# Group-norm weight preparation for the first layer: wider stacked 1x1 weights, statistics buffering, and the lead-in schedule of loads

A Trainium2 kernel in Tile, reviewed for correctness before it was run.

## The reference

~~~python
import numpy as np
import jax
import jax.numpy as jnp
def _softmax(x, axis=-1):
    return jax.nn.softmax(x, axis=axis)
def _gelu(x):
    return jax.nn.gelu(x, approximate=True)
def _silu(x):
    return jax.nn.silu(x)
def _sigmoid(x):
    return jax.nn.sigmoid(x)
def _layernorm(x, axis=-1, eps=1e-5):
    m = jnp.mean(x, axis=axis, keepdims=True)
    v = jnp.var(x, axis=axis, keepdims=True)
    return (x - m) / jnp.sqrt(v + eps)
def _scatter_add(tgt, idx, src, axis=0):
    return tgt.at[idx].add(src)
def _segment_sum(src, seg, n):
    return jax.ops.segment_sum(src, seg, n)
kernel_name = 'mk_conv_preact_d2_conv_nchw256_27b024'
def setup_inputs(seed: int = 0):
    np.random.seed(seed)
    _w = jnp.asarray
    def _rec_inputs():
        import jax
        import jax.numpy as jnp
        _gk = jax.random.key(seed)
        x = 7.22e-05 + 1 * jax.random.normal(jax.random.fold_in(_gk, 1), (8, 256, 64, 64), jnp.float32)
        return x
    x = _rec_inputs()
    def _L0_conv_setup():
        import jax, jax.numpy as jnp
        import numpy as np
        B, C_IN, H, W = (8, 256, 64, 64)
        REL, OUT, SHARE, K = (32, 256, 8, 3)
        G = OUT // SHARE
        MID = REL * (K * K + 1)
        WOUT = K * K * OUT // SHARE
        EPS = 1e-05
        def _conv1x1(x, w, b=None):
            y = jnp.einsum('bchw,oc->bohw', x, w)
            if b is not None:
                y = y + b[None, :, None, None]
            return y
        def _bn(x, g, b, m, v):
            scale = g / jnp.sqrt(v + EPS)
            return x * scale[None, :, None, None] + (b - m * scale)[None, :, None, None]
        def _unfold3(xp):
            h, w = (xp.shape[2] - 2, xp.shape[3] - 2)
            return jnp.stack([xp[:, :, i:i + h, j:j + w] for i in range(K) for j in range(K)], axis=2)
        key = jax.random.key(seed)
        ks = jax.random.split(key, 24)
        n = lambda k, sh, s=0.05: jax.random.normal(k, sh, jnp.float32) * s
        u = lambda k, sh: jax.random.uniform(k, sh, jnp.float32, 0.5, 1.5)
        return {'x': jax.random.normal(ks[0], (B, C_IN, H, W), jnp.float32), 'w1': n(ks[1], (REL, C_IN)), 'b1': n(ks[2], (REL,)), 'w2': n(ks[3], (REL, C_IN)), 'b2': n(ks[4], (REL,)), 'w3': n(ks[5], (OUT, C_IN)), 'b3': n(ks[6], (OUT,)), 'bn1_g': u(ks[7], (MID,)), 'bn1_b': n(ks[8], (MID,)), 'bn1_m': n(ks[9], (MID,)), 'bn1_v': u(ks[10], (MID,)), 'cw1': n(ks[11], (G, MID)), 'bn2_g': u(ks[12], (G,)), 'bn2_b': n(ks[13], (G,)), 'bn2_m': n(ks[14], (G,)), 'bn2_v': u(ks[15], (G,)), 'cw2': n(ks[16], (WOUT, G)), 'cb2': n(ks[17], (WOUT,))}
    _L0_conv_all = _L0_conv_setup()
    _L0_conv_in = {k: v for k, v in _L0_conv_all.items() if k in ('w1', 'b1', 'w2', 'b2', 'w3', 'b3', 'bn1_g', 'bn1_b', 'bn1_m', 'bn1_v', 'cw1', 'bn2_g', 'bn2_b', 'bn2_m', 'bn2_v', 'cw2', 'cb2', )}
    del _L0_conv_all
    def _L1_conv_setup():
        import jax, jax.numpy as jnp
        import numpy as np
        C = 256
        HEAD = 4
        HD = C // HEAD
        KA = 7
        KC = 3
        PAD = (1 * (KA - 1) + 1) // 2
        B, H, W = (2, 48, 48)
        def _position(h, w):
            loc_w = jnp.tile(jnp.linspace(-1.0, 1.0, w)[None, :], (h, 1))
            loc_h = jnp.tile(jnp.linspace(-1.0, 1.0, h)[:, None], (1, w))
            return jnp.stack([loc_w, loc_h], 0)
        def _unfold(x, k):
            h = x.shape[-2] - k + 1
            w = x.shape[-1] - k + 1
            return jnp.stack([x[..., i:i + h, j:j + w] for i in range(k) for j in range(k)], axis=-3)
        def _dwconv(x, wgt):
            return jax.lax.conv_general_dilated(x, wgt, window_strides=(1, 1), padding=[(1, 1), (1, 1)], dimension_numbers=('NCHW', 'OIHW', 'NCHW'), feature_group_count=x.shape[1])
        def _shift_kernels():
            k = np.zeros((KC * KC, KC, KC), dtype=np.float32)
            for i in range(KC * KC):
                k[i, i // KC, i % KC] = 1.0
            return k[np.arange(C) % (KC * KC)][:, None]
        def _c1x1(x, wgt, bias):
            return jnp.einsum('oc,bchw->bohw', wgt, x) + bias[None, :, None, None]
        key = jax.random.key(seed)
        ks = jax.random.split(key, 12)
        s = C ** (-0.5)
        base = jnp.asarray(_shift_kernels())
        return {'x': jax.random.normal(ks[0], (B, C, H, W), jnp.float32), 'Wq': jax.random.normal(ks[1], (C, C), jnp.float32) * s, 'bq': jax.random.normal(ks[2], (C,), jnp.float32) * 0.01, 'Wk': jax.random.normal(ks[3], (C, C), jnp.float32) * s, 'bk': jax.random.normal(ks[4], (C,), jnp.float32) * 0.01, 'Wv': jax.random.normal(ks[5], (C, C), jnp.float32) * s, 'bv': jax.random.normal(ks[6], (C,), jnp.float32) * 0.01, 'Wp': jax.random.normal(ks[7], (HD, 2), jnp.float32) * 0.5, 'bp': jax.random.normal(ks[8], (HD,), jnp.float32) * 0.01, 'Wfc': jax.random.normal(ks[9], (C * KC * KC, C), jnp.float32) * s, 'w1': base + 0.01 * jax.random.normal(ks[10], (C, 1, KC, KC), jnp.float32), 'w2': base + 0.01 * jax.random.normal(ks[11], (C, 1, KC, KC), jnp.float32), 'rate1': jnp.asarray(0.5, jnp.float32), 'rate2': jnp.asarray(0.5, jnp.float32)}
    _L1_conv_all = _L1_conv_setup()
    _L1_conv_in = {k: v for k, v in _L1_conv_all.items() if k in ('Wq', 'bq', 'Wk', 'bk', 'Wv', 'bv', 'Wp', 'bp', 'Wfc', 'w1', 'w2', 'rate1', 'rate2', )}
    del _L1_conv_all
    return {
        "x": x,
        "L0_conv_w1": _L0_conv_in["w1"],
        "L0_conv_b1": _L0_conv_in["b1"],
        "L0_conv_w2": _L0_conv_in["w2"],
        "L0_conv_b2": _L0_conv_in["b2"],
        "L0_conv_w3": _L0_conv_in["w3"],
        "L0_conv_b3": _L0_conv_in["b3"],
        "L0_conv_bn1_g": _L0_conv_in["bn1_g"],
        "L0_conv_bn1_b": _L0_conv_in["bn1_b"],
        "L0_conv_bn1_m": _L0_conv_in["bn1_m"],
        "L0_conv_bn1_v": _L0_conv_in["bn1_v"],
        "L0_conv_cw1": _L0_conv_in["cw1"],
        "L0_conv_bn2_g": _L0_conv_in["bn2_g"],
        "L0_conv_bn2_b": _L0_conv_in["bn2_b"],
        "L0_conv_bn2_m": _L0_conv_in["bn2_m"],
        "L0_conv_bn2_v": _L0_conv_in["bn2_v"],
        "L0_conv_cw2": _L0_conv_in["cw2"],
        "L0_conv_cb2": _L0_conv_in["cb2"],
        "L1_conv_Wq": _L1_conv_in["Wq"],
        "L1_conv_bq": _L1_conv_in["bq"],
        "L1_conv_Wk": _L1_conv_in["Wk"],
        "L1_conv_bk": _L1_conv_in["bk"],
        "L1_conv_Wv": _L1_conv_in["Wv"],
        "L1_conv_bv": _L1_conv_in["bv"],
        "L1_conv_Wp": _L1_conv_in["Wp"],
        "L1_conv_bp": _L1_conv_in["bp"],
        "L1_conv_Wfc": _L1_conv_in["Wfc"],
        "L1_conv_w1": _L1_conv_in["w1"],
        "L1_conv_w2": _L1_conv_in["w2"],
        "L1_conv_rate1": _L1_conv_in["rate1"],
        "L1_conv_rate2": _L1_conv_in["rate2"],
    }
def reference(x, L0_conv_w1, L0_conv_b1, L0_conv_w2, L0_conv_b2, L0_conv_w3, L0_conv_b3, L0_conv_bn1_g, L0_conv_bn1_b, L0_conv_bn1_m, L0_conv_bn1_v, L0_conv_cw1, L0_conv_bn2_g, L0_conv_bn2_b, L0_conv_bn2_m, L0_conv_bn2_v, L0_conv_cw2, L0_conv_cb2, L1_conv_Wq, L1_conv_bq, L1_conv_Wk, L1_conv_bk, L1_conv_Wv, L1_conv_bv, L1_conv_Wp, L1_conv_bp, L1_conv_Wfc, L1_conv_w1, L1_conv_w2, L1_conv_rate1, L1_conv_rate2):
    import jax
    import jax.numpy as jnp
    def _L0_conv_ref(x, w1, b1, w2, b2, w3, b3, bn1_g, bn1_b, bn1_m, bn1_v, cw1, bn2_g, bn2_b, bn2_m, bn2_v, cw2, cb2):
        import jax, jax.numpy as jnp
        import numpy as np
        B, C_IN, H, W = (8, 256, 64, 64)
        REL, OUT, SHARE, K = (32, 256, 8, 3)
        G = OUT // SHARE
        MID = REL * (K * K + 1)
        WOUT = K * K * OUT // SHARE
        EPS = 1e-05
        def _conv1x1(x, w, b=None):
            y = jnp.einsum('bchw,oc->bohw', x, w)
            if b is not None:
                y = y + b[None, :, None, None]
            return y
        def _bn(x, g, b, m, v):
            scale = g / jnp.sqrt(v + EPS)
            return x * scale[None, :, None, None] + (b - m * scale)[None, :, None, None]
        def _unfold3(xp):
            h, w = (xp.shape[2] - 2, xp.shape[3] - 2)
            return jnp.stack([xp[:, :, i:i + h, j:j + w] for i in range(K) for j in range(K)], axis=2)
        x1 = _conv1x1(x, w1, b1)
        x2 = _conv1x1(x, w2, b2)
        x3 = _conv1x1(x, w3, b3)
        x2p = jnp.pad(x2, ((0, 0), (0, 0), (1, 1), (1, 1)), mode='reflect')
        x2u = _unfold3(x2p).reshape(B, REL * K * K, H, W)
        h = jnp.concatenate([x1, x2u], axis=1)
        h = jax.nn.relu(_bn(h, bn1_g, bn1_b, bn1_m, bn1_v))
        h = _conv1x1(h, cw1)
        h = jax.nn.relu(_bn(h, bn2_g, bn2_b, bn2_m, bn2_v))
        w = _conv1x1(h, cw2, cb2)
        w = w.reshape(B, G, K * K, H, W)
        x3p = jnp.pad(x3, ((0, 0), (0, 0), (1, 1), (1, 1)))
        x3u = _unfold3(x3p).reshape(B, G, SHARE, K * K, H, W)
        out = jnp.einsum('bgskhw,bgkhw->bgshw', x3u, w).reshape(B, OUT, H, W)
        return out
    def _L1_conv_ref(x, Wq, bq, Wk, bk, Wv, bv, Wp, bp, Wfc, w1, w2, rate1, rate2):
        import jax, jax.numpy as jnp
        import numpy as np
        C = 256
        HEAD = 4
        HD = C // HEAD
        KA = 7
        KC = 3
        PAD = (1 * (KA - 1) + 1) // 2
        B, H, W = (2, 48, 48)
        def _position(h, w):
            loc_w = jnp.tile(jnp.linspace(-1.0, 1.0, w)[None, :], (h, 1))
            loc_h = jnp.tile(jnp.linspace(-1.0, 1.0, h)[:, None], (1, w))
            return jnp.stack([loc_w, loc_h], 0)
        def _unfold(x, k):
            h = x.shape[-2] - k + 1
            w = x.shape[-1] - k + 1
            return jnp.stack([x[..., i:i + h, j:j + w] for i in range(k) for j in range(k)], axis=-3)
        def _dwconv(x, wgt):
            return jax.lax.conv_general_dilated(x, wgt, window_strides=(1, 1), padding=[(1, 1), (1, 1)], dimension_numbers=('NCHW', 'OIHW', 'NCHW'), feature_group_count=x.shape[1])
        def _shift_kernels():
            k = np.zeros((KC * KC, KC, KC), dtype=np.float32)
            for i in range(KC * KC):
                k[i, i // KC, i % KC] = 1.0
            return k[np.arange(C) % (KC * KC)][:, None]
        def _c1x1(x, wgt, bias):
            return jnp.einsum('oc,bchw->bohw', wgt, x) + bias[None, :, None, None]
        b, c, h, w = x.shape
        n = h * w
        kk = KA * KA
        pe = jnp.einsum('dc,chw->dhw', Wp, _position(h, w)) + bp[:, None, None]
        q = (_c1x1(x, Wq, bq) * HD ** (-0.5)).reshape(b * HEAD, HD, n)
        k = _c1x1(x, Wk, bk).reshape(b * HEAD, HD, h, w)
        v = _c1x1(x, Wv, bv).reshape(b * HEAD, HD, h, w)
        rpad = ((0, 0), (0, 0), (PAD, PAD), (PAD, PAD))
        uk = _unfold(jnp.pad(k, rpad, mode='reflect'), KA).reshape(b * HEAD, HD, kk, n)
        uv = _unfold(jnp.pad(v, rpad, mode='reflect'), KA).reshape(b * HEAD, HD, kk, n)
        upe = _unfold(jnp.pad(pe, rpad[1:], mode='reflect'), KA).reshape(HD, kk, n)
        att = jnp.einsum('bdn,bdkn->bnk', q, uk + upe[None])
        att = jax.nn.softmax(att, axis=-1)
        out_att = jnp.einsum('bnk,bdkn->bdn', att, uv).reshape(b, c, h, w)
        kc2 = KC * KC
        wts = jnp.einsum('oc,bchw->bohw', Wfc, x).reshape(b, C, kc2, h, w)
        wts = jax.nn.softmax(wts, axis=2)
        xr = jnp.broadcast_to(x[:, None], (b, kc2, c, h, w)).reshape(b * kc2, c, h, w)
        hid = jax.nn.relu(_dwconv(xr, w1))
        oc = _dwconv(hid, w2).reshape(b, kc2, C, h, w)
        out_conv = jnp.sum(oc * wts.transpose(0, 2, 1, 3, 4), axis=1)
        return rate1 * out_att + rate2 * out_conv
    def _gn(v, G=32, eps=1e-5):
        B_, C_, H_, W_ = v.shape
        g = v.reshape(B_, G, C_ // G, H_, W_)
        m = jnp.mean(g, axis=(2, 3, 4), keepdims=True)
        s = jnp.var(g, axis=(2, 3, 4), keepdims=True)
        return ((g - m) / jnp.sqrt(s + eps)).reshape(v.shape)
    def _ln_c(v, eps=1e-6):
        m = jnp.mean(v, axis=1, keepdims=True)
        s = jnp.var(v, axis=1, keepdims=True)
        return (v - m) / jnp.sqrt(s + eps)
    def _ln_t(v, eps=1e-5):
        m = jnp.mean(v, axis=-1, keepdims=True)
        s = jnp.var(v, axis=-1, keepdims=True)
        return (v - m) / jnp.sqrt(s + eps)
    def _to_tokens(v):
        B_, C_, H_, W_ = v.shape
        return v.reshape(B_, C_, H_ * W_).transpose(0, 2, 1)
    def _from_tokens(t, like):
        B_, C_, H_, W_ = like.shape
        return t.transpose(0, 2, 1).reshape(B_, C_, H_, W_)
    x = x + _L0_conv_ref(_gn(x), L0_conv_w1, L0_conv_b1, L0_conv_w2, L0_conv_b2, L0_conv_w3, L0_conv_b3, L0_conv_bn1_g, L0_conv_bn1_b, L0_conv_bn1_m, L0_conv_bn1_v, L0_conv_cw1, L0_conv_bn2_g, L0_conv_bn2_b, L0_conv_bn2_m, L0_conv_bn2_v, L0_conv_cw2, L0_conv_cb2)
    x = x + _L1_conv_ref(_gn(x), L1_conv_Wq, L1_conv_bq, L1_conv_Wk, L1_conv_bk, L1_conv_Wv, L1_conv_bv, L1_conv_Wp, L1_conv_bp, L1_conv_Wfc, L1_conv_w1, L1_conv_w2, L1_conv_rate1, L1_conv_rate2)
    return x
~~~

## The kernel before

This version passed the check below.

Parts that the change does not touch are left out, as marked.

~~~python
from contextlib import ExitStack
import numpy as np
import concourse.bass as bass
import concourse.tile as tile
from concourse import mybir
from concourse.masks import make_identity
from concourse._compat import with_exitstack
F32 = mybir.dt.float32
BF16 = mybir.dt.bfloat16
AF = mybir.ActivationFunctionType
ALU = mybir.AluOpType
AX = mybir.AxisListType
PSUM = bass.MemoryType.PSUM
DRAM = bass.MemoryType.DRAM
P = 128
C = 256
NCT = C // P
H = W = 64
HW = H * W
R = 8
BAND = R * W
NB = H // R
GN_EPS = 1e-5
BN_EPS = 1e-5
REL = 32
KK = 9
NQR = P // REL
SR = R // NQR
SHARE = C // REL
PIECE = SR * W
RUN = (SR - 1) * (W + 2) + W
HALF = P // 2
HP = W + 2
HR = R + 2
HEADS = 4
HD = C // HEADS
KA = 7
PAD = KA // 2
WP = W + 2 * PAD
TQ = 8
NT = W // TQ
NQ = TQ * TQ
RP = R + 2 * PAD
KW = TQ + 2 * PAD
NKEY = KW * KW
CHUNK = R * KW
NPROB = 2 * CHUNK
NEG = -1.0e30
TABLES = "natural_log_exp_and_others"
AHEAD = NB + 4
AHEAD0 = AHEAD + NB + 1
STEPS = NCT * NT // 2
TAPS = (((0, 1), (2,)), ((3,), (4,)), ((5,), (6,)), ((7,), (8,))), tuple(((k, k + 1, k + 2), ()) for k in (0, 3, 6))
TAPS_AT = (-1, 1, 3, 5), (0, 2, 4)
PRODUCTS_AT = ((1, 2, 4), (1, 2), (1, 2), (1, 2)), ((7, 14, 10), (9, 17, 13), (12, 20, 16))
CB3, CBQ, CBK, CBP, CWP0, CWP1, CW1, CW2, CBV = 0, 1, 2, 3, 4, 5, 6, 15, 24
NCHAN = 25
PG, PB, PM, PV, PB21, PG2, PB2, PM2, PV2, PCB2 = 0, 3, 6, 9, 12, 13, 14, 15, 16, 17
NPAR = 26
RLOC, RR1, RR2 = 0, WP, WP + 1
NROW = WP + 2
def taps(first, last, i, j):
    r0, r1 = max(first, 1 - i), min(last, H + 1 - i)
    return r0, r1, max(0, 1 - j), min(W, W + 1 - j)
@with_exitstack
def conv_layers_kernel(ctx: ExitStack, tc: tile.TileContext, ins: dict, out: bass.AP):
    nc = tc.nc
    x_in = ins["x"]
    B = x_in.shape[0]
    const = ctx.enter_context(tc.tile_pool(name="const", bufs=1))
    def x_tile(use, b, i):
        bufs = {"xs": 1, "xc": 2, "xr": 2}[use]
        return w0.tile([P, NCT, BAND], F32, tag=use, name=f"{use}_{b}_{i}", bufs=bufs)
# ... lines 74 to 76 left out
            out=t, in_=x_in[b].rearrange("(t p) n -> p t n", p=P)[:, :, i * BAND : (i + 1) * BAND]
        )
        return t
    late = []
    def load(name, shape, src=None, now=True):
        t = const.tile(shape, F32, name=f"c_{name}")
        late.append(lambda: nc.scalar.dma_start(out=t, in_=ins[name] if src is None else src))
        if now:
            late.pop()()
        return t
    nc.scalar.preload_act_table_set(TABLES)
    gmat = load("gmat", [P, P])
    par = load("par", [P, NPAR])
    chan = load("chan", [P, NCT, NCHAN], ins["chan"].rearrange("(t p) n -> p t n", p=P))
    rowp = load("rowp", [P, NROW], ins["rowp"].partition_broadcast(P))
    w12 = load("w12", [P, NCT, 2 * REL], ins["w12"].rearrange("(t p) n -> p t n", p=P))
    w3 = load("w3", [P, NCT, C], ins["w3"].rearrange("(t p) n -> p t n", p=P))
    c1 = load("c1", [P, 3, REL])
    gq = load("gq", [P, P])
    gc = load("gc", [P, NCT, P])
    c2 = load("c2", [P, KK, HALF], now=False)
    wq = load("wq", [P, NCT, C], ins["wq"].rearrange("(t p) n -> p t n", p=P), now=False)
    wk = load("wk", [P, NCT, C], ins["wk"].rearrange("(t p) n -> p t n", p=P), now=False)
    wv = load("wv", [P, NCT, C], ins["wv"].rearrange("(t p) n -> p t n", p=P), now=False)
    wfc_in = ins["wfc"].rearrange("(t p) k n -> p t k n", p=P)
    wfc = load("wfc", [P, NCT, KK - 1, C], wfc_in[:, :, : KK - 1], now=False)
    ident = const.tile([P, P], F32, name="ident")
    make_identity(nc, ident)
    mask = load("mask", [P, NKEY], now=False)
    probs = [const.tile([P, 2, NPROB], F32, name=f"prob_{i}") for i in range(3)]
    x3n = [const.tile([P, R, HP], F32, name=f"x3n_{ct}") for ct in range(NCT)]
    h2n = [const.tile([P, SR, HP], F32, name=f"h2n_{i}") for i in range(2)]
    h2s = const.tile([P, SR, HP], F32, name="h2s")
    for t in probs + x3n + h2n + [h2s]:
        nc.gpsimd.memset(t, 0.0)
    def inverse_root(v):
        nc.scalar.activation(v, v, AF.Ln)
        nc.scalar.activation(v, v, AF.Exp, scale=-0.5)
    def rstd_(out_, var, eps):
        nc.vector.tensor_scalar(out_, var, eps, None, ALU.add)
        inverse_root(out_)
    bn1s = const.tile([P, 3], F32, name="bn1s")
    bn1b = const.tile([P, 3], F32, name="bn1b")
    bn2s = const.tile([P, 1], F32, name="bn2s")
    bn2b = const.tile([P, 1], F32, name="bn2b")
# ... lines 122 to 129 left out
    bq = const.tile([P, NCT], F32, name="bq")
# ... lines 131 to 133 left out
    bv = const.tile([P, NCT], F32, name="bv")
# ... lines 135 to 137 left out
    pecol = const.tile([P, W], F32, name="pecol")
    perow = const.tile([P, WP], F32, name="perow")
# ... lines 140 to 143 left out
    stat = ctx.enter_context(tc.tile_pool(name="stat", bufs=2))
    w0 = ctx.enter_context(tc.tile_pool(name="l0", bufs=2))
    w1 = ctx.enter_context(tc.tile_pool(name="l1", bufs=2))
    ps = ctx.enter_context(tc.tile_pool(name="ps", bufs=1, space=PSUM))
    dram = ctx.enter_context(tc.tile_pool(name="dram", bufs=3 * NB, space=DRAM))
    def layer1_loads():
        last = w1.tile([P, NCT, 1, C], F32, tag="oc", name="last", bufs=1)
        for f in late:
            f()
        nc.scalar.dma_start(out=last, in_=wfc_in[:, :, KK - 1 :])
        def first():
            nc.vector.tensor_scalar(wv, wv, rate1, None, ALU.mult)
        def difference(kt):
            nc.vector.tensor_sub(wfc[:, kt], wfc[:, kt], last[:, kt].to_broadcast([P, KK - 1, C]))
        return [first, lambda: difference(0), lambda: difference(1)]
    class Image:
        def __init__(self):
# ... lines 161 to 173 left out
    def gn_affine(sts, means, name, done):
        n = len(sts)
        mv = stat.tile([P, n, 2], F32, name=f"mv_{name}", tag=f"mv{n}")
        for ct, st in enumerate(sts):
            nc.vector.bn_aggr(mv[:, ct, :], st)
        mean, var = mv[:, :, 0], mv[:, :, 1]
        gm, d, sc, bi = (stat.tile([P, n], F32, name=f"{v}_{name}", tag=f"{v}{n}") for v in ("gm", "d", "sc", "bi"))
        def group_means(v, k):
            pg = ps.tile([P, n], F32, name=f"pg_{name}_{k}", tag="gen", bufs=4)
# ... lines 183 to 187 left out
        def a2(pg):
            nc.vector.tensor_copy(gm, pg)
            for ct in range(n):
                c = slice(ct, ct + 1)
                nc.vector.tensor_scalar(d[:, c], pg[:, c], mean[:, c], None, ALU.subtract)
                nc.vector.tensor_scalar(d[:, c], d[:, c], d[:, c], var[:, c], ALU.mult, ALU.add)
            after(5, a3)
        def a3():
            pg = group_means(d, 1)
            after(2, lambda: a4(pg))
        def a4(pg):
            nc.vector.tensor_scalar(sc, pg, GN_EPS, None, ALU.add)
            after(2, a5)
        def a5():
            inverse_root(sc)
            after(4, a6)
        def a6():
            for ct in range(n):
                c = slice(ct, ct + 1)
                nc.vector.tensor_scalar(bi[:, c], gm[:, c], sc[:, c], -1.0, ALU.mult, ALU.mult)
            done(sc, bi)
        after(3, a1)
    def first_stats(b, i, use="xs", t=None, n=9):
        im = images[b]
        if i == 0:
            im.st0 = stat.tile([P, NCT, NB, 6], F32, tag="st", name=f"st0_{b}")
        x = load_x(b, i, use, t)
        def take():
            for ct in range(NCT):
                nc.vector.bn_stats(im.st0[:, ct, i, :], x[:, ct, :])
        after(n, take)
        return x
    def scaled_weights(b):
        im = images[b]
        def scale(sc, bi):
            im.w12s = w0.tile([P, NCT, 2 * REL], F32, tag="w12s", name=f"w12s_{b}", bufs=1)
            im.w3s = w0.tile([P, NCT, C], F32, tag="w3s", name=f"w3s_{b}", bufs=1)
            for kt in range(NCT):
                nc.scalar.activation(im.w12s[:, kt], w12[:, kt], AF.Copy, scale=sc[:, kt : kt + 1])
                nc.scalar.activation(im.w3s[:, kt], w3[:, kt], AF.Copy, scale=sc[:, kt : kt + 1])
            after(5, lambda: through(bi))
        def through(bi):
            pb = ps.tile([P, 1 + NCT], F32, tag="gen", name=f"pb_{b}", bufs=4)
            for m, to, w in ((0, 0, w12), (0, 64, w12), (1, 0, w3[:, :, :P]), (2, 0, w3[:, :, P:])):
                for kt in range(NCT):
                    nc.tensor.matmul(
                        pb[to : to + w.shape[2], m : m + 1], w[:, kt], bi[:, kt : kt + 1],
                        start=(kt == 0), stop=(kt == NCT - 1),
                    )
            after(2, lambda: biases(pb))
        def biases(pb):
            im.bias = w0.tile([P, 1 + NCT], F32, tag="bias", name=f"bias_{b}")
            nc.vector.tensor_add(im.bias[:, 0:1], pb[:, 0:1], par[:, PB21 : PB21 + 1])
            for ct in range(NCT):
                nc.vector.tensor_add(
                    im.bias[:, 1 + ct : 2 + ct], pb[:, 1 + ct : 2 + ct], chan[:, ct, CB3 : CB3 + 1]
                )
        gn_affine([im.st0[:, ct] for ct in range(NCT)], gmat, f"a{b}", scale)
    def small_maps(b, i, home):
        im = images[b]
        p12 = home[:, 2 * P :].rearrange("p (r c) -> p r c", r=R // 2)
        for kt in range(NCT):
            for u in range(2):
                nc.tensor.matmul(
                    p12[64 * u : 64 * u + 64], im.w12s[:, kt, :],
                    im.xc[i][:, kt, u * BAND // 2 : (u + 1) * BAND // 2],
                    start=(kt == 0), stop=(kt == NCT - 1),
                )
        im.x2[i] = w0.tile([P, HR, W], F32, tag="x2", name=f"x2_{b}_{i}", bufs=2)
        return lambda u: write_maps(b, i, p12, u)
    def write_maps(b, i, p12, half):
        im = images[b]
        t, bias = im.x2[i], im.bias
        for u in half:
            r, o = u * R // 2, 64 * u
            for q, (dst, src) in enumerate(((1, 0), (0, 0), (0, 1))):
                n = W - (q != 1)
                nc.scalar.activation(
# ... lines 266 to 282 left out
    def value_maps(b, i, mt, alone):
        im = images[b]
        if mt == 0:
            im.x3[i] = dram.tile([C, R, HP], F32, tag="x3", name=f"x3_{b}_{i}")
        p3 = ps.tile([P, BAND], F32, tag="gen", name=f"p3_{b}_{i}_{mt}", bufs=4)
        for kt in range(NCT):
            nc.tensor.matmul(
                p3, im.w3s[:, kt, mt * P : (mt + 1) * P], im.xc[i][:, kt, :],
                start=(kt == 0), stop=(kt == NCT - 1),
            )
        p3 = p3.rearrange("p (r c) -> p r c", r=R)
        bias = im.bias[:, 1 + mt : 2 + mt]
        if b == 0 and i < 2:
            nc.vector.tensor_scalar(x3n[mt][:, :, 1 : 1 + W], p3, bias, None, ALU.add)
        else:
# ... lines 298 to 300 left out
    def values_by_group(b, i):
        im = images[b]
        t = im.x3q[i] = w0.tile([P, SHARE, SR + 2, HP], F32, tag="x3q", name=f"x3q_{b}_{i}", bufs=2)
        x3 = {j: im.x3[j].rearrange("(g s) r c -> g s r c", s=SHARE) for j in range(max(i - 1, 0), min(i + 2, NB))}
        for q in range(NQR):
            d = t[q * REL : (q + 1) * REL]
            lo, hi = max(q * SR - 1, 0), min(q * SR + SR + 1, R)
            nc.sync.dma_start(out=d[:, :, lo - q * SR + 1 : hi - q * SR + 1], in_=x3[i][:, :, lo:hi])
            if q == 0 and i == 0:
                nc.gpsimd.memset(d[:, :, 0], 0.0)
            elif q == 0:
                nc.sync.dma_start(out=d[:, :, 0], in_=x3[i - 1][:, :, R - 1])
            if q == NQR - 1 and i == NB - 1:
                nc.gpsimd.memset(d[:, :, SR + 1], 0.0)
            elif q == NQR - 1:
                nc.sync.dma_start(out=d[:, :, SR + 1], in_=x3[i + 1][:, :, 0])
    def x_by_group(b, i, alone):
        tag, pool = ("ex", w1) if alone else ("xg", w0)
        t = pool.tile([P, SHARE, SR, W], F32, tag=tag, name=f"xg_{b}_{i}", bufs=3 if alone else 2)
        images[b].xg[i] = t
        nc.sync.dma_start(out=t.rearrange("p s r c -> p (s r c)"), in_=ins["xg"][b, i])
    def hidden_maps(b, i, alone, gap):
        im = images[b]
        hids = []
        h2 = h2n[i % 2][:, :, :W]
        def hidden(t):
            n = P if t == 0 else 96
            tag, bufs = ("hid", 2) if alone or t < 2 else ("xs", 1)
            hid = w0.tile([P, R, W], F32, tag=tag, name=f"hid_{b}_{i}_{t}", bufs=bufs)
            nc.scalar.activation(
                hid[:n], im.x2[i][:n, t : t + R, :], AF.Relu, bias=bn1b[:n, t : t + 1], scale=bn1s[:n, t : t + 1]
            )
            hids.append(hid)
        def conv(home, first, last, start, stop):
            ph = home[:, 2 * P : 3 * P].rearrange("p (r c) -> p r c", r=SR)
            for t in range(first, last):
                n = P if t == 0 else 96
                for q in range(NQR):
                    nc.tensor.matmul(
                        ph[q * REL : (q + 1) * REL], c1[:n, t], hids[t][:n, q * SR : (q + 1) * SR],
                        start=(t == start), stop=(t == stop),
                    )
            return ph
        def relu(v):
            for a, z in ((0, HALF), (HALF, 0)):
                o, z = slice(a, a + HALF), slice(z, z + HALF)
                nc.scalar.activation(h2s[o, :, :W], v[z], AF.Relu, bias=bn2b[z], scale=bn2s[z])
            nc.scalar.activation(h2, v, AF.Relu, bias=bn2b, scale=bn2s)
        def inner(home):
            ph = conv(home, 0, 3, 0, 2)
# ... lines 351 to 353 left out
        if alone:
            home = ps.tile([P, 4 * P], F32, tag="acc", name=f"ph_{b}_{i}")
# ... lines 356 to 361 left out
    def tap_weights(b, i, u, alone, at):
# ... lines 363 to 366 left out
        pws = [
            ps.tile([P, len(lot), SR * HP], F32, tag="gen", name=f"pw_{b}_{i}_{u}_{r}", bufs=4)
            for r, lot in enumerate(lots) if lot
        ]
        side = [slice(0, HALF), slice(HALF, P)]
        for m in range(len(lots[0])):
            for q in range(2):
                for r, lot in enumerate(lots):
                    if m < len(lot):
                        h2 = (h2n[i % 2] if q == r else h2s)[side[r]].rearrange("p r c -> p (r c)")
                        nc.tensor.matmul(pws[r][side[q], m], c2[side[r], lot[m]], h2, start=True, stop=True)
        weights = [pw[:, m] for pw, lot in zip(pws, lots) for m in range(len(lot))]
        def product(j):
            k = ks[j]
            if alone and j == n - 1:
                prod = w1.tile([P, NCT, RP, W], F32, tag="yp", name=f"prod_{b}_{i}_{k}", bufs=3)
                prod = prod.rearrange("p t r c -> p (t r c)")[:, : SHARE * SR * HP]
                prod = prod.rearrange("p (s n) -> p s n", s=SHARE)
            else:
                prod = w0.tile([P, SHARE, SR * HP], F32, tag="prod", name=f"prod_{b}_{i}_{k}", bufs=3)
# ... lines 387 to 391 left out
            )
            if alone and j == n - 1:
                after(9, lambda: gather(prod))
            else:
# ... lines 396 to 413 left out
        def take():
            x = im.xg[i]
            if i == 0:
                im.st1 = stat.tile([P, 2 * NB, 6], F32, tag="st1", name=f"st1_{b}")
# ... lines 418 to 420 left out
            im.x1[i] = dram.tile([NQR, NCT, P, PIECE], F32, tag="x1", name=f"x1_{b}_{i}")
# ... lines 422 to 432 left out
    def norm_rows(b):
        im = images[b]
        def keep(sc, bi):
            both = stat.tile([P, 2], F32, name=f"both_{b}", tag="both")
            nc.vector.tensor_copy(both[:, 0:1], sc)
            nc.vector.tensor_copy(both[:, 1:2], bi)
            after(3, lambda: by_channel(both))
        def by_channel(both):
            pg = ps.tile([P, NCT, 2], F32, tag="gen", name=f"pgc_{b}", bufs=4)
# ... lines 442 to 444 left out
        def take(pg):
            im.aff = stat.tile([P, NCT, 2], F32, name=f"aff_{b}", tag="aff")
            nc.vector.tensor_copy(im.aff, pg)
        gn_affine([im.st1], gq, f"b{b}", keep)
    def load_x1(b, i, ct, to, queue):
        queue.dma_start(
            out=to.rearrange("p (q n) -> p q n", q=NQR),
            in_=images[b].x1[i].rearrange("q t p n -> t p q n")[ct],
        )
    def load_rows(b, i, queue):
        im = images[b]
        yp = im.yp[i] = w1.tile([P, NCT, RP, W], F32, tag="yp", name=f"yp_{b}_{i}", bufs=3)
        def rows(at, j, q, first, last):
            v = yp[:, :, at : at + (last - first) // W].rearrange("p t r c -> p t (r c)")
            queue.dma_start(out=v, in_=im.x1[j][q].rearrange("t p n -> p t n")[:, :, first:last])
        for ct in range(NCT):
            load_x1(b, i, ct, yp[:, ct, PAD : PAD + R].rearrange("p r c -> p (r c)"), queue)
# ... lines 462 to 467 left out
    def normalise(b, i, ct):
        im = images[b]
        v = im.yp[i][:, ct, PAD if i == 0 else 0 : PAD + R if i == NB - 1 else RP]
        nc.scalar.activation(v, v, AF.Identity, bias=im.aff[:, ct, 1:2], scale=im.aff[:, ct, 0:1])
    def strided(v, at, *dims):
        return bass.AP(v.tensor, v.offset + at, [v.ap[0], *dims])
    def value_rows(j):
        first, last = (PAD, R + 1) if j == 0 else (0, R) if j < NB else (R - 1, R + PAD)
        return first, last, first if j < NB else 0
    def values(b, j, half):
        im = images[b]
        if half == 0:
            tag, bufs = ("ex", 3) if (b, j) == (0, 1) else ("vc", 1)
            im.vc[j] = w1.tile([P, R // 2, C], F32, tag=tag, name=f"vc_{b}_{j}", bufs=bufs)
        vc, yp = im.vc[j], im.yp[min(j, NB - 1)]
        first, last, _ = value_rows(j)
        pv = ps.tile([P, 2, C], F32, tag="gen", name=f"pv_{b}_{j}_{half}", bufs=4)
        for g in range(2):
            r = first + 4 * half + 2 * g
            if r >= last:
                break
# ... lines 489 to 497 left out
    def store_values(b, j):
        im = images[b]
        vc = im.vc[j]
        vd = im.vd[j] = dram.tile([R + 1, WP, C], F32, tag="v", name=f"vd_{b}_{j}")
# ... lines 502 to 515 left out
    def value_tile(b, j, u):
        im = images[b]
        vd = im.vd[j]
        vt = im.vt[j, u] = w1.tile([CHUNK, 2, C], F32, tag="vt", name=f"vt_{b}_{j}_{u}", bufs=11)
# ... lines 520 to 525 left out
    def position(b, i):
        first, last = new_keys(i)
        n, a = last - first, i * R + first
        pe = images[b].pe[i] = w1.tile([P, KW - PAD, W], F32, tag="pe", name=f"pe_{b}_{i}", bufs=1)
# ... lines 530 to 537 left out
        kept[i] = dram.tile([P, n, W], F32, tag=f"pe{i}", name=f"pe_{i}", bufs=1)
        after(9, lambda: nc.sync.dma_start(out=kept[i], in_=pe[:, :n]))
    kept = {}
    def key_block(b, i, ct):
        im = images[b]
        if (i, ct) not in im.kb:
            kb = im.kb[i, ct] = w1.tile([P, KW, WP], F32, tag="kb", name=f"kb_{b}_{i}_{ct}", bufs=3)
            if i:
                nc.gpsimd.tensor_copy(kb[:, : 2 * PAD], im.kb[i - 1, ct][:, R:])
    def queries(b, i, ct):
# ... lines 548 to 550 left out
        qb = im.qb[i, ct] = w1.tile([P, NT, TQ, TQ], F32, tag="qb", name=f"qb_{nm}")
        pq = ps.tile([P, R, W], F32, tag="gen", name=f"pq_{nm}", bufs=4)
# ... lines 553 to 561 left out
    def keys(b, i, ct):
# ... lines 563 to 568 left out
        for a in range(first, last, R):
            n = min(R, last - a)
            pk = ps.tile([P, R, W], F32, tag="gen", name=f"pk_{b}_{i}_{ct}_{a}", bufs=4)
# ... lines 572 to 577 left out
        def finish():
            for a, n, pk in pieces:
                nc.vector.scalar_tensor_tensor(
                    kb[:, a : a + n, PAD : PAD + W], pk[:, :n], bk, pe[:, a - first : a - first + n],
                    ALU.add, ALU.add,
                )
                for d in range(1, PAD + 1):
                    src = (W, n), (W - 1 - 2 * d, 2)
                    nc.vector.scalar_tensor_tensor(
                        strided(kb, a * WP + PAD - d, (WP, n), (W - 1 + 2 * d, 2)), strided(pk, d, *src), bk,
                        strided(pe, (a - first) * W + d, *src), ALU.add, ALU.add,
                    )
            if i in (0, NB - 1):
                after(2, reflect)
        def reflect():
            for d in range(1, PAD + 1):
                to, at = (PAD - d, PAD + d) if i == 0 else (last - 1 + d, last - 1 - d)
                nc.scalar.copy(kb[:, to], kb[:, at])
        return finish
    half = [slice(0, HD), slice(HD, P)]
    turn = [0]
    def score_tile(nm):
        return ps.tile([P, 2, 512], F32, tag="sco", name=f"sco_{nm}")
# ... lines 601 to 612 left out
    def masked(nm, m, sco):
        prob = probs[turn[0] % len(probs)]
        turn[0] += 1
        nmax = w1.tile([P, 2], F32, tag="nmax", name=f"nmax_{nm}", bufs=4)
# ... lines 617 to 621 left out
    def exponentials(nm, prob, nmax):
        tot = w1.tile([P, 2], F32, tag="tot", name=f"tot_{nm}", bufs=4)
        for h in range(2):
            nc.scalar.activation(
                prob[:, h, :NKEY], prob[:, h, :NKEY], AF.Exp, bias=nmax[:, h : h + 1], scale=-1.0,
                accum_out=tot[:, h : h + 1],
            )
        return tot
    def probabilities(prob, tot):
        nc.vector.reciprocal(tot, tot)
        for h in range(2):
            nc.scalar.activation(prob[:, h, :NKEY], prob[:, h, :NKEY], AF.Copy, scale=tot[:, h : h + 1])
    def transposed(nm, prob):
        ptp = ps.tile([CHUNK, 2, 2, P], F32, tag="gen", name=f"ptp_{nm}", bufs=4)
# ... lines 636 to 638 left out
        pt = w1.tile([CHUNK, 2, 2, P], F32, tag="pt", name=f"pt_{nm}")
# ... lines 640 to 655 left out
    def small_tile(nm):
        return ps.tile([P, 4 * P], F32, tag="small", name=f"small_{nm}")
# ... lines 658 to 663 left out
    def depthwise_begin(b, i, ct):
# ... lines 665 to 669 left out
        hid = im.hid[i, ct] = w1.tile([P, R + 2, W], F32, tag="hid1", name=f"hid1_{nm}", bufs=3)
        if i:
            nc.scalar.copy(hid[:, 0:2], im.hid[i - 1, ct][:, R : R + 2])
        for ra0, rb0 in ((lo, lo + 1), (lo + 1, hi)) if i == 0 else ((lo, hi),):
            acc = ps.tile([P, R, W], F32, tag="acc", name=f"acc1_{nm}_{ra0}")
            nc.scalar.activation(
                acc[:, : rb0 - ra0], yp[:, ct, PAD + ra0 - r0 : PAD + rb0 - r0], AF.Copy,
                scale=chan[:, ct, CW1 + 4 : CW1 + 5],
            )
            def tap(k, acc=acc, ra0=ra0, rb0=rb0):
# ... lines 680 to 686 left out
            def relu(acc=acc, ra0=ra0, rb0=rb0):
                nc.scalar.activation(hid[:, ra0 - r0 + 1 : rb0 - r0 + 1, :], acc[:, : rb0 - ra0], AF.Relu)
            ks = [k for k in range(KK) if k != 4 and taps(ra0, rb0, k // 3, k % 3)[0] < taps(ra0, rb0, k // 3, k % 3)[1]]
            if rb0 < hi:
                for k in ks:
# ... lines 692 to 694 left out
    def depthwise_middle(b, i, ct):
        r0 = i * R
        hid = images[b].hid[i, ct]
        acc = ps.tile([P, R, W], F32, tag="acc", name=f"acc2_{b}_{i}_{ct}")
        nc.scalar.activation(acc, hid[:, 1 : R + 1, :], AF.Copy, scale=chan[:, ct, CW2 + 4 : CW2 + 5])
        def tap(k):
            ra, rb, ca, cb = taps(r0, r0 + R, k // 3, k % 3)
# ... lines 702 to 708 left out
    def depthwise_end(b, i, ct, acc):
        oc = w1.tile([P, BAND], F32, tag="oc", name=f"oc_{b}_{i}_{ct}", bufs=1)
        nc.scalar.activation(oc, acc.rearrange("p r c -> p (r c)"), AF.Copy, scale=rate2)
        return oc
    def branch_weights(b, i, ct, m, j, ex):
        pf = ps.tile([P, R, W], F32, tag="gen", name=f"pf_{b}_{i}_{ct}_{m}_{j}", bufs=4)
        for kt in range(NCT):
            nc.tensor.matmul(
                pf, wfc[:, kt, 2 * m + j, ct * P : (ct + 1) * P],
                images[b].yp[i][:, kt, PAD : PAD + R],
                start=(kt == 0), stop=(kt == NCT - 1),
            )
        nc.scalar.activation(ex[:, j].rearrange("p (r c) -> p r c", r=R), pf, AF.Exp)
    def dynamic_sum(b, i, ct, ex, oc):
        tot = w1.tile([P, BAND], F32, tag="tots", name=f"tot_{b}_{i}_{ct}", bufs=1)
# ... lines 724 to 733 left out
        rec = w1.tile([P, BAND // 2], F32, tag="rec", name=f"rec_{b}_{i}_{ct}", bufs=1)
# ... lines 735 to 750 left out
    def beside(g, s):
        b, i = divmod(g, NB)
        bn, inx = divmod(g + 1, NB)
        head, mid, end = [], [], []
        early = i in (0, NB - 1)
        if g >= 0:
            if s == 2:
                mid.append(lambda: keys(b, i, 1) if early else queries(b, i, 1))
            if s == 3 and early:
                head.append(lambda: queries(b, i, 1))
            if s == 3 and not early:
                head.append(lambda: keys(b, i, 1))
        edge = inx in (0, NB - 1)
        if 0 <= g + 1 < B * NB:
# ... lines 765 to 768 left out
            if s == 7:
                head.append(lambda: queries(bn, inx, 0) if edge else keys(bn, inx, 0))
        made = [(b, i + 2, (4, 5))] if g >= 0 and i < NB - 1 else []
        if i == NB - 1 and 0 <= b + 1 < B:
            made = [(b + 1, 0, (3, 4)), (b + 1, 1, (5, 7 if g >= 0 else 6))]
        for bb, j, d in made:
            if s in d and (j < NB or s == d[0]):
                mid.append(lambda bb=bb, j=j, d=d: values(bb, j, d.index(s)))
            if s == d[1]:
                end.append(lambda bb=bb, j=j: store_values(bb, j))
            if s == d[1] + 1 and j in (0, NB):
                end.append(lambda bb=bb, j=j: mirror_rows(bb, j))
            if s == 7 and j != 1:
                for u in range(NT // 2):
                    end.append(lambda bb=bb, j=j, u=u: value_tile(bb, j, u))
        if g >= 0 and i == 0 and s in (0, 2):
            for u in (s, s + 1):
                mid.append(lambda u=u: value_tile(b, 1, u))
        nxt = [(b, i + 2, 0)] if g > 0 and i + 2 < NB else [(0, 2, 5)] if g == -1 else []
        if i == NB - 1 and 0 <= b + 1 < B:
            nxt += [(b + 1, 0, 0), (b + 1, 1, 2)]
        for bb, ii, d in nxt:
# ... lines 791 to 795 left out
        alone = g < 0
        if 0 <= g + AHEAD < B * NB:
            bq_, iq = divmod(g + AHEAD, NB)
            if alone and s == 0:
                mid.append(lambda: small_maps(bq_, iq, small_tile(f"{bq_}_{iq}"))((0, 1)))
            if s == (2 if alone else 0):
                (mid if alone else end).append(lambda: value_maps(bq_, iq, 0, alone))
            if s == (3 if alone else 1):
                mid.append(lambda: value_maps(bq_, iq, 1, alone))
        if 0 <= g + AHEAD - 1 < B * NB and s == (2 if alone else 1):
            bh, ih = divmod(g + AHEAD - 1, NB)
            def hidden():
                parts = hidden_maps(bh, ih, alone, 4 if g < -1 else 8)
                if not alone:
                    convs.extend(parts)
            end.append(hidden)
        for gt, st in ((g, s), (g + 1, s - STEPS)):
            front = gt < -1
            if 0 <= gt + AHEAD - 2 < B * NB and st in TAPS_AT[front]:
                u = TAPS_AT[front].index(st)
                end.append(
                    lambda gt=gt, u=u, front=front: tap_weights(
                        *divmod(gt + AHEAD - 2, NB), u, front, PRODUCTS_AT[front][u]
                    )
                )
        return head, mid, end
    def steer(g, s):
        b, i = divmod(g, NB)
        if s == (2 if g >= 0 else 3) and i == NB - 2 and 0 <= b + 1 < B:
            norm_rows(b + 1)
        n = g + AHEAD + 1
        if s == 2 and n % NB == 0 and 0 < n < B * NB:
            scaled_weights(n // NB)
        if s == (3 if g < -1 else 2) and g + AHEAD0 < B * NB:
            first_stats(*divmod(g + AHEAD0, NB), n=15 if g >= -1 else 40 if g > -AHEAD else 60)
        if s == 5 and 0 <= g + 1 < B * NB:
            bn, inx = divmod(g + 1, NB)
            xr = images[bn].xr[inx] = x_tile("xr", bn, inx)
            for ct in range(NCT):
                load_x1(bn, inx, ct, xr[:, ct], nc.sync)
        if s == (0 if g < 0 else 4) and 0 <= g + 1 + AHEAD < B * NB:
            bn, inx = divmod(g + 1 + AHEAD, NB)
            if inx not in images[bn].xc:
                images[bn].xc[inx] = load_x(bn, inx, "xc")
        if s == 5 and 0 <= g - 1 + AHEAD < B * NB:
            values_by_group(*divmod(g - 1 + AHEAD, NB))
        if s == 4 and 0 <= g - 1 + AHEAD < B * NB:
            x_by_group(*divmod(g - 1 + AHEAD, NB), g < -2)
    with tc.manual_schedule():
        for i, use in enumerate(("xc", "xc", "xr", "xr", "xs", None, None, None)):
            t = None
            if use is None:
                t = w1.tile([P, NCT, RP, W], F32, tag="yp", name=f"x_{i}", bufs=3)
                t = t.rearrange("p t r c -> p t (r c)")[:, :, :BAND]
            x = first_stats(0, i, use, t)
            if use == "xc":
                images[0].xc[i] = x
            advance()
        for r in range(NB, AHEAD0 - AHEAD):
            first_stats(*divmod(r, NB))
        for _ in range(10):
            advance()
# ... lines 858 to 863 left out
        for g in range(-AHEAD, B * NB):
            b, i = divmod(g, NB)
            for s in range(STEPS):
                ct, m = divmod(s, NT // 2)
                head, mid, end = beside(g, s)
                if s == 1:
                    mid, maps = maps + mid, []
                steer(g, s)
                if g >= 0:
                    nm = f"{b}_{i}_{ct}_{m}"
                    weighted = []
                    if m % 2 == 0:
# ... lines 876 to 879 left out
                        weighted, pending = weigh_steps(pending, small), []
                        if s == 0 and g + AHEAD < B * NB:
                            write = small_maps(*divmod(g + AHEAD, NB), small)
                            mid.append(lambda write=write: write((0,)))
                            maps.append(lambda write=write: write((1,)))
                        if s == 6 and convs:
                            convs.pop()(small)
                        if before is not None:
# ... lines 888 to 898 left out
                if g >= 0:
                    ex, exb = w1.tile([P, 2, BAND], F32, tag="ex", name=f"ex_{nm}", bufs=3), ex if m else None
# ... lines 901 to 920 left out
                if g >= 0:
# ... lines 922 to 927 left out
                    if m == NT // 2 - 1:
                        oc = depthwise_end(b, i, ct, conv[1])
                        after(4, lambda a=(b, i, ct, ex, oc): dynamic_sum(*a))
                if s % 4 == 3 and 0 <= (g * NCT + ct + 1) < B * NB * NCT:
                    gn, cn = divmod(g * NCT + ct + 1, NCT)
                    conv = depthwise_begin(*divmod(gn, NB), cn)
                advance()
                for f in end:
                    f()
                if g >= 0 and m % 2 == 0:
                    odd = masked(f"{b}_{i}_{ct}_{m + 1}", m + 1, sco)
                advance()
        for last in (before, None):
            for a, po in weigh_steps(pending, small_tile(f"end{last is None}")):
                add_values(*a, po)
            pending = [] if last is None else [(last[:-1], transposed("end", last[-1]))]
        for _ in range(40):
            advance()
def _layout(inputs):
    a = {k.replace("L0_conv_", "a_").replace("L1_conv_", "b_"): np.asarray(v) for k, v in inputs.items()}
    f = np.float32
    arr = {"x": a["x"].reshape(a["x"].shape[0], C, HW)}
    quarters = arr["x"].reshape(-1, REL, SHARE, NB, NQR, PIECE)
    arr["xg"] = quarters.transpose(0, 3, 4, 1, 2, 5).reshape(-1, NB, P, SHARE * PIECE)
    arr["w12"] = np.concatenate([a["a_w2"].T, a["a_w1"].T], axis=1)
    arr["w3"] = a["a_w3"].T
    def branch(v):
        o = np.zeros((P, 3) + v.shape[1:], f)
        u = v[REL:].reshape((REL, 3, 3) + v.shape[1:])
        o[:96] = np.moveaxis(u, 2, 0).reshape((96, 3) + v.shape[1:])
        o[96:, 0] = v[:REL]
        return o
    arr["c1"] = branch(a["a_cw1"].T)
    quarter = np.tile(np.eye(REL, dtype=f) / NQR, (NQR, 1))
    arr["gq"] = np.tile(quarter, (1, NQR))
    arr["gc"] = np.repeat(quarter, SHARE, axis=1).reshape(P, NCT, P)
    par = np.zeros((P, NPAR), f)
    for at, n in ((PG, "g"), (PB, "b"), (PM, "m"), (PV, "v")):
        par[:, at : at + 3] = branch(a[f"a_bn1_{n}"])
    par[:, PB21] = np.concatenate([a["a_b2"], a["a_b1"]] * 2)
    for at, n in ((PG2, "g"), (PB2, "b"), (PM2, "m"), (PV2, "v")):
        par[:, at] = np.tile(a[f"a_bn2_{n}"], NQR)
    par[:, PCB2 : PCB2 + KK] = np.tile(a["a_cb2"].reshape(REL, KK), (NQR, 1))
    arr["par"] = par
    c2 = a["a_cw2"].reshape(REL, KK, REL).transpose(2, 1, 0)
    arr["c2"] = np.zeros((P, KK, HALF), f)
    for q in range(NQR):
        o = q * REL % HALF
        arr["c2"][q * REL : (q + 1) * REL, :, o : o + REL] = c2
    chan = np.zeros((C, NCHAN), f)
    chan[:, CB3] = a["a_b3"]
    chan[:, CBQ] = a["b_bq"]
    chan[:, CBK] = a["b_bk"]
    chan[:, CBV] = a["b_bv"]
    chan[:, CBP] = np.tile(a["b_bp"], HEADS)
    chan[:, CWP0 : CWP0 + 2] = np.tile(a["b_Wp"], (HEADS, 1))
    chan[:, CW1 : CW1 + KK] = a["b_w1"].reshape(C, KK)
    chan[:, CW2 : CW2 + KK] = a["b_w2"].reshape(C, KK)
    arr["chan"] = chan
    arr["wq"], arr["wk"], arr["wv"] = a["b_Wq"].T, a["b_Wk"].T, a["b_Wv"].T
    arr["wfc"] = a["b_Wfc"].reshape(C, KK, C)[:, [0, 1, 2, 3, 5, 6, 7, 8, 4]].transpose(2, 1, 0)
    loc = np.pad(np.linspace(-1.0, 1.0, W, dtype=f), PAD, mode="reflect")
    arr["rowp"] = np.concatenate(
        [loc, a["b_rate1"].reshape(1), a["b_rate2"].reshape(1)]
    )
    arr["gmat"] = np.kron(np.eye(P // 8, dtype=f), np.full((8, 8), 0.125, f))
    q, k = np.arange(NQ), np.arange(NKEY)
    dr = k[None] // KW - q[:, None] // TQ
    dc = k[None] % KW - q[:, None] % TQ
    inside = (dr >= 0) & (dr < KA) & (dc >= 0) & (dc < KA)
    arr["mask"] = np.tile(np.where(inside, 0.0, NEG).astype(f), (2, 1))
    return {n: np.ascontiguousarray(v) for n, v in arr.items()}
def kernel(**inputs):
    import concourse.bacc as bacc
# ... lines 1002 to 1004 left out
    aps = {
        n: nc.dram_tensor(f"in_{n}", a.shape, mybir.dt.from_np(a.dtype), kind="ExternalInput").ap()
        for n, a in arrays.items()
    }
    shape = arrays["x"].shape
    out = nc.dram_tensor("out_x", shape, F32, kind="ExternalOutput").ap()
    with tile.TileContext(nc) as tc:
        conv_layers_kernel(tc, aps, out)
    r = run_bass_kernel_spmd(nc, [{f"in_{n}": a for n, a in arrays.items()}], core_ids=[0])
    return r.results[0]["out_x"].reshape(shape[0], C, H, W)
~~~

## The change

The 1x1 weights `w12` are stored twice side by side, so the bias product of the folded group norm fills all 128 PSUM partitions with one matmul pair instead of two half-height pairs. The statistics tile `st0` goes to a single buffer to pay for most of the extra SBUF. The schedule is retuned: a longer gap before `a6`, later statistics loads in the first two lead-in bands, and at band -1 `values_by_group` moved ahead of the `xr` load that would hold up its queue.

~~~diff
--- before.py
+++ after.py
@@ -88,9 +88,9 @@
     gmat = load("gmat", [P, P])
     par = load("par", [P, NPAR])
     chan = load("chan", [P, NCT, NCHAN], ins["chan"].rearrange("(t p) n -> p t n", p=P))
     rowp = load("rowp", [P, NROW], ins["rowp"].partition_broadcast(P))
-    w12 = load("w12", [P, NCT, 2 * REL], ins["w12"].rearrange("(t p) n -> p t n", p=P))
+    w12 = load("w12", [P, NCT, 4 * REL], ins["w12"].rearrange("(t p) n -> p t n", p=P))
     w3 = load("w3", [P, NCT, C], ins["w3"].rearrange("(t p) n -> p t n", p=P))
     c1 = load("c1", [P, 3, REL])
     gq = load("gq", [P, P])
     gc = load("gc", [P, NCT, P])
@@ -199,9 +199,9 @@
             nc.vector.tensor_scalar(sc, pg, GN_EPS, None, ALU.add)
             after(2, a5)
         def a5():
             inverse_root(sc)
-            after(4, a6)
+            after(7, a6)
         def a6():
             for ct in range(n):
                 c = slice(ct, ct + 1)
                 nc.vector.tensor_scalar(bi[:, c], gm[:, c], sc[:, c], -1.0, ALU.mult, ALU.mult)
@@ -209,9 +209,9 @@
         after(3, a1)
     def first_stats(b, i, use="xs", t=None, n=9):
         im = images[b]
         if i == 0:
-            im.st0 = stat.tile([P, NCT, NB, 6], F32, tag="st", name=f"st0_{b}")
+            im.st0 = stat.tile([P, NCT, NB, 6], F32, tag="st", name=f"st0_{b}", bufs=1)
         x = load_x(b, i, use, t)
         def take():
             for ct in range(NCT):
                 nc.vector.bn_stats(im.st0[:, ct, i, :], x[:, ct, :])
@@ -222,17 +222,17 @@
         def scale(sc, bi):
             im.w12s = w0.tile([P, NCT, 2 * REL], F32, tag="w12s", name=f"w12s_{b}", bufs=1)
             im.w3s = w0.tile([P, NCT, C], F32, tag="w3s", name=f"w3s_{b}", bufs=1)
             for kt in range(NCT):
-                nc.scalar.activation(im.w12s[:, kt], w12[:, kt], AF.Copy, scale=sc[:, kt : kt + 1])
+                nc.scalar.activation(im.w12s[:, kt], w12[:, kt, : 2 * REL], AF.Copy, scale=sc[:, kt : kt + 1])
                 nc.scalar.activation(im.w3s[:, kt], w3[:, kt], AF.Copy, scale=sc[:, kt : kt + 1])
             after(5, lambda: through(bi))
         def through(bi):
             pb = ps.tile([P, 1 + NCT], F32, tag="gen", name=f"pb_{b}", bufs=4)
-            for m, to, w in ((0, 0, w12), (0, 64, w12), (1, 0, w3[:, :, :P]), (2, 0, w3[:, :, P:])):
+            for m, w in enumerate((w12, w3[:, :, :P], w3[:, :, P:])):
                 for kt in range(NCT):
                     nc.tensor.matmul(
-                        pb[to : to + w.shape[2], m : m + 1], w[:, kt], bi[:, kt : kt + 1],
+                        pb[:, m : m + 1], w[:, kt], bi[:, kt : kt + 1],
                         start=(kt == 0), stop=(kt == NCT - 1),
                     )
             after(2, lambda: biases(pb))
         def biases(pb):
@@ -825,20 +825,21 @@
             norm_rows(b + 1)
         n = g + AHEAD + 1
         if s == 2 and n % NB == 0 and 0 < n < B * NB:
             scaled_weights(n // NB)
-        if s == (3 if g < -1 else 2) and g + AHEAD0 < B * NB:
-            first_stats(*divmod(g + AHEAD0, NB), n=15 if g >= -1 else 40 if g > -AHEAD else 60)
-        if s == 5 and 0 <= g + 1 < B * NB:
+        if s == (6 if g < 2 - AHEAD else 3 if g < -1 else 2) and g + AHEAD0 < B * NB:
+            first_stats(*divmod(g + AHEAD0, NB), n=15 if g >= -1 else 28 if g == 1 - AHEAD else 40)
+        first = g == -1
+        if s == 5 + first and 0 <= g + 1 < B * NB:
             bn, inx = divmod(g + 1, NB)
             xr = images[bn].xr[inx] = x_tile("xr", bn, inx)
             for ct in range(NCT):
                 load_x1(bn, inx, ct, xr[:, ct], nc.sync)
         if s == (0 if g < 0 else 4) and 0 <= g + 1 + AHEAD < B * NB:
             bn, inx = divmod(g + 1 + AHEAD, NB)
             if inx not in images[bn].xc:
                 images[bn].xc[inx] = load_x(bn, inx, "xc")
-        if s == 5 and 0 <= g - 1 + AHEAD < B * NB:
+        if s == 5 - first and 0 <= g - 1 + AHEAD < B * NB:
             values_by_group(*divmod(g - 1 + AHEAD, NB))
         if s == 4 and 0 <= g - 1 + AHEAD < B * NB:
             x_by_group(*divmod(g - 1 + AHEAD, NB), g < -2)
     with tc.manual_schedule():
@@ -948,9 +949,9 @@
     f = np.float32
     arr = {"x": a["x"].reshape(a["x"].shape[0], C, HW)}
     quarters = arr["x"].reshape(-1, REL, SHARE, NB, NQR, PIECE)
     arr["xg"] = quarters.transpose(0, 3, 4, 1, 2, 5).reshape(-1, NB, P, SHARE * PIECE)
-    arr["w12"] = np.concatenate([a["a_w2"].T, a["a_w1"].T], axis=1)
+    arr["w12"] = np.concatenate([a["a_w2"].T, a["a_w1"].T] * 2, axis=1)
     arr["w3"] = a["a_w3"].T
     def branch(v):
         o = np.zeros((P, 3) + v.shape[1:], f)
         u = v[REL:].reshape((REL, 3, 3) + v.shape[1:])
~~~

## The check

The check is the build for the chip, then a run in the instruction-level simulator with its race detector on. The run must end, and the outputs must be finite and agree with the reference within bounds. The ways it can end:

A. it passes
B. a data race: two accesses to the same memory (SBUF, PSUM or DRAM) that nothing orders, a PSUM bank conflict among them
C. a semaphore race: a wait that different increments can meet, or an increment or clear that is not ordered with a wait and can change what the wait sees
D. deadlock or hang: instructions wait on each other for ever, whether the build finds the cycle, the simulator stops, or the run times out
E. NaN or inf turns up in an output or on the way
F. wrong values: finite, but they differ from the reference by more than the check allows
G. a read of memory that was never written or still holds another tile's data, or an access out of bounds
H. the build refuses the kernel: no space, an operand or instruction that the hardware rules do not allow, or a check of the builder such as low-precision accumulation
I. the chip stops the program with an error

## The review, before the run

**Statistics tile `st0`, now `bufs=1` (least trusted).** Each image's `st0_b` is written by VectorE `bn_stats` in `take` and read by VectorE `bn_aggr` at the top of `gn_affine`, called from `scaled_weights(b)`. With one slot, the first `bn_stats` of image b+1 needs the release of `st0_b`, so it must follow `bn_aggr` of image b.

- In the main loop this holds. `scaled_weights(b)` runs at g = 8b-13, s = 2, because `n = g + AHEAD + 1` with AHEAD = 12. `first_stats(b+1, 0)` runs at g + 21 = 8(b+1), the same g. It comes at s = 3, or later in the same `steer` call at s = 2, and its `take` is delayed further.
- In the lead-in it does not hold. `for r in range(NB, AHEAD0 - AHEAD)` is `range(8, 9)`, so `first_stats(1, 0)` is called before the loop with n = 9. Then `for _ in range(10): advance()` fires its `take`.
- `scaled_weights(0)` cannot come from `steer`, which requires `0 < n`. `small_maps` needs `im.w12s` at g = -12, s = 0. The only place left is the omitted lines after those ten advances.

VectorE order is therefore eight takes of image 0, then `bn_stats` into `st0_1`, then `bn_aggr` of `st0_0`. The write waits for a slot whose last reader stands behind it on the same engine. Two default buffers hid this before.

The same inversion on `xs` is harmless. The load of (1,0) is issued before `take` of (0,4), but the waiting side is a DMA queue and the reader is VectorE. For `st` both sides are VectorE. Under `tc.manual_schedule()` the written order per engine should be kept, so the cycle should surface when the kernel is built. The only escape is a scheduler that lets `bn_aggr` overtake the blocked `bn_stats`.

**Wider `w12`.** `np.concatenate([w2.T, w1.T] * 2, axis=1)` gives [256, 128], matching `[P, NCT, 4 * REL]`. `scale` takes `w12[:, kt, : 2 * REL]`, so `w12s` is unchanged. `pb[:, 0]` holds the same 64 sums in both halves, as the two old matmuls produced, and `par[:, PB21]` is already doubled. Safe.

**PSUM group order in `pb`.** The three columns share a bank, and each column's pair starts only after the previous pair has stopped. The Trainium skill's page "PSUM — Partial Sum Buffer" says a starting matmul clears written-bits over the bank and leaves data alone, so finished columns survive. Safe.

**Space.** `w12` grows by 512 bytes per partition and `st` gives back 2·8·6·4 = 384, a net 128. A rough sum of the visible tiles is close to the 208 KiB usable, so a refusal is possible.

**Longer chain, `after(7, a6)`.** Scale and bias come three advances later. In the old code, 40 advances from g = -6, s = 3 had to end before `scaled_weights(1)` at g = -5, s = 2. That implies at least six advances per step in the lead-in. Six steps then give 36 or more, against roughly 28 needed. The lead-in count after `scaled_weights(0)` is hidden and must also have that slack.

**Retimed statistics.** At six advances per step, takes of (1,1), (1,2), (1,3) fall near 76, 112 and 154. They stay in order and well before `bn_aggr` of image 1.

**Band -1.** `values_by_group(1, 2)` at s = 4 reads `im.x3[3]`, whose second half is made at s = 3 in `mid`. This is correct only if the hidden store is issued within that step; a longer deferral would read unwritten DRAM. The `xr` load moves later, which cannot break its dependency on `x1`.

**Numerics.** The arithmetic is otherwise identical.

Chances: A 0.22, B 0.02, C 0.01, D 0.62, E 0.02, F 0.02, G 0.03, H 0.05, I 0.01.

Forecast: D

## The result

The version deadlocked.

~~~text
DeadlockException: Deadlock detected!
Tile xs_1_1_259 (needed by I-260, InstDMACopy from kernel.py::76) is waiting for a slot of tag 'xs' of pool 'l0' (bufs=1); all of that tag's slots are held by xs_1_0_164.
Tile st0_1_163 (needed by I-182, InstBNStats from kernel.py::217) is waiting for a slot of tag 'st' of pool 'stat' (bufs=1); all of that tag's slots are held by st0_0_146.
If the tiles on a line above must be live at the same time, raise bufs= for their tag or give some of them another tag.
  line 1012, in kernel: with tile.TileContext(nc) as tc:
~~~

## The repair

A later version passed the same check. Against the failing version:

~~~diff
--- before.py
+++ after.py
@@ -203,22 +203,22 @@
             after(7, a6)
         def a6():
             for ct in range(n):
                 c = slice(ct, ct + 1)
                 nc.vector.tensor_scalar(bi[:, c], gm[:, c], sc[:, c], -1.0, ALU.mult, ALU.mult)
             done(sc, bi)
         after(3, a1)
     def first_stats(b, i, use="xs", t=None, n=9):
         im = images[b]
-        if i == 0:
-            im.st0 = stat.tile([P, NCT, NB, 6], F32, tag="st", name=f"st0_{b}", bufs=1)
         x = load_x(b, i, use, t)
         def take():
+            if i == 0:
+                im.st0 = stat.tile([P, NCT, NB, 6], F32, tag="st", name=f"st0_{b}", bufs=1)
             for ct in range(NCT):
                 nc.vector.bn_stats(im.st0[:, ct, i, :], x[:, ct, :])
         after(n, take)
         return x
     def scaled_weights(b):
         im = images[b]
         def scale(sc, bi):
             im.w12s = w0.tile([P, NCT, 2 * REL], F32, tag="w12s", name=f"w12s_{b}", bufs=1)
             im.w3s = w0.tile([P, NCT, C], F32, tag="w3s", name=f"w3s_{b}", bufs=1)
@@ -847,19 +847,19 @@
             t = None
             if use is None:
                 t = w1.tile([P, NCT, RP, W], F32, tag="yp", name=f"x_{i}", bufs=3)
                 t = t.rearrange("p t r c -> p t (r c)")[:, :, :BAND]
             x = first_stats(0, i, use, t)
             if use == "xc":
                 images[0].xc[i] = x
             advance()
         for r in range(NB, AHEAD0 - AHEAD):
-            first_stats(*divmod(r, NB))
+            first_stats(*divmod(r, NB), n=11)
         for _ in range(10):
             advance()
         scaled_weights(0)
         for _ in range(32):
             advance()
         for n, f in zip((10, 40, 70), layer1_loads()):
             after(n, f)
         pending, before, conv, convs, maps = [], None, None, [], []
         for g in range(-AHEAD, B * NB):
~~~

## Which parts matter

Each of these was run through the same check:

- only the part of the repair at lines 212 to 216 (from `if i == 0:`) of the failing version: deadlocked, as before
- only the part of the repair at lines 856 to 856 (from `first_stats(*divmod(r, NB))`) of the failing version: passed the check

## Why

The fault is that `bufs=1` on `st0` meets a lead-in in which image 1's first statistics are written before image 0's are read.

The order in code, reading `after(n, f)` as firing on the n-th `advance()` (its body is left out):

1. Eight calls of `first_stats(0, i, ...)`, each followed by one `advance()`.
2. `for r in range(NB, AHEAD0 - AHEAD)` is `range(8, 9)`, so `first_stats(1, 0)` runs with the default `n=9`.
3. Ten `advance()` calls. The `take` of (0,7) fires at the eighth and the `take` of (1,0) at the ninth. This last one holds the first write into `st0_1`.
4. `scaled_weights(0)`, shown in the repair's context directly after those ten advances. It calls `gn_affine`, whose body issues `nc.vector.bn_aggr(mv[:, ct, :], st)` at once. This is the only reader of `st0_0` in the printed code.

A tile gets its slot at its first write. The waiter is the `bn_stats` of step 3 and the slot's holder is `st0_0`. The holder is released only after the `bn_aggr` of step 4, which comes later in code and on the same engine. The `bn_stats` waits for that release, and `bn_aggr` does not overtake it, so neither moves. This is the message's second line: `st0_1_163`, needed by an `InstBNStats` from line 217, with all slots held by `st0_0_146`.

The message's first line is a consequence. That blocked `take` is the reader of `xs_1_0`, so the `xs` slot never frees. The next statistics load is `first_stats(1, 1)`, made at g = -12, s = 6, since -12 + 21 = 9. Its DMA from line 76 then waits for `xs_1_0_164`. Raising the `xs` buffers would leave the `st` cycle in place (not run).

Before the change, `st` had the pool's default of two slots, so `st0_1` took the second and the early write did no harm. In the main loop one slot is enough. `scaled_weights(b)` and `first_stats(b + 1, 0)` fall in the same band, g = 8b - 13. The former runs first, and the latter's `take` is deferred further.

The repair that counts is `first_stats(*divmod(r, NB), n=11)`. Eleven exceeds the ten advances, so the `take` of (1,0) fires on the first of the 32 advances after `scaled_weights(0)`. In code the two `bn_aggr` calls now precede the first `bn_stats` into `st0_1`, and the slot is handed over in order. Run alone, this line passed. It is a cure, because the last read really does come before the reuse.

Moving the `stat.tile(...)` call into `take` has nothing to do with it. Run alone, it deadlocked as before, as expected when the slot goes by first write and not by the `tile()` call. The wider `w12`, the merged matmuls in `through`, `after(7, a6)` and the retimed loads all stand unchanged in the version that passed.

The evidence does not settle by which rule `bn_aggr` is kept behind the blocked write. `tc.manual_schedule()` is the likely one, but its body is not shown. Going back to two slots for `st` is the other plain repair, but whether it would fit beside the wider `w12` is not run.

## On a chip

Nothing reaches a chip as built, since the build itself stops. If the written order were forced through, the code implies that VectorE would either wait for a release standing behind it in its own queue, which the Trainium skill's page "PSUM — Partial Sum Buffer" describes as strict FIFO, or, without the wait, overwrite the band-0 entries of image 0's statistics before they are aggregated.

## The review in hindsight

The review was right in letter and in cause. The deciding step was placing the two VectorE accesses in code order: `range(8, 9)` makes `first_stats(1, 0)` run before the loop, "Then `for _ in range(10): advance()` fires its `take`", and `scaled_weights(0)` was inferred to stand after those advances because `steer` requires `0 < n`. The repair's context shows it exactly there.

The review also separated the early `xs` load, whose waiter is a DMA queue, from the `st` case, where both sides are VectorE. That holds: the `xs` line in the message concerns a later load and follows from the blocked `take`.

It left open "a scheduler that lets `bn_aggr` overtake the blocked `bn_stats`". The result closes that escape.

## What to carry to other kernels

When a tag goes from two buffers to one, find for each hand-over the last read of the old tile and the first write of the new one in code order, with deferred callbacks counted out. Do this for the lead-in separately from the steady loop, because their delays differ. If the write comes first on the same engine, and the written order is kept there as it was here, one slot deadlocks. Moving the `tile()` call does not help, since the slot goes by the first write; move the write instead.
